# A change to a kernel

A Trainium2 kernel in Tile. Each change is traced through the code before it is run; then its result is given, and at the end why.

## The inputs

The reference program's inputs, by name, type and shape:

~~~text
x: float32 [1, 256, 256, 128]
L0_conv_mask: float32 [1, 256, 256]
L0_conv_ln_w: float32 [128]
L0_conv_ln_b: float32 [128]
L0_conv_w_tri: float32 [128, 4]
L0_conv_w_q: float32 [128, 128]
L0_conv_w_k: float32 [128, 128]
L0_conv_w_v: float32 [128, 128]
L0_conv_w_g: float32 [128, 128]
L0_conv_b_g: float32 [128]
L0_conv_w_o: float32 [128, 128]
L0_conv_b_o: float32 [128]
L1_conv_in_proj_w: float32 [512, 128]
L1_conv_conv_w: float32 [256, 1, 3, 3]
L1_conv_conv_b: float32 [256]
L1_conv_x_proj_w: float32 [4, 40, 256]
L1_conv_dt_projs_w: float32 [4, 256, 8]
L1_conv_dt_projs_b: float32 [4, 256]
L1_conv_A_logs: float32 [1024, 16]
L1_conv_Ds: float32 [1024]
L1_conv_ln_w: float32 [256]
L1_conv_ln_b: float32 [256]
L1_conv_out_proj_w: float32 [128, 256]
~~~

## The kernel

This version passes the check below. Parts that the changes do not touch are left out, as marked.

~~~python
import itertools
import math
from contextlib import ExitStack
import numpy as np
import concourse.bass as bass
import concourse.tile as tile
from concourse import mybir
from concourse.masks import make_identity
from concourse._compat import with_exitstack
F32 = mybir.dt.float32
AF = mybir.ActivationFunctionType
ALU = mybir.AluOpType
AX = mybir.AxisListType
PSUM = bass.MemoryType.PSUM
DRAM = bass.MemoryType.DRAM
P = 128
IMG = 256
NT = IMG * IMG
C = 128
NH = 4
HC = 32
DI = 256
NS = 16
DTR = 8
KD = 4
WIN = 8
BW = 64
NSEQ = BW // WIN
SEQ = 2 * WIN * WIN
GS = 4
GT = GS * SEQ
NQ = 4
NBLK = 4
FLOOR = -40.0
EPS = 1e-5
INF = 1e9
# ... lines 37 to 83 left out
):
    nc = tc.nc
    dram = ctx.enter_context(tc.tile_pool(name="dram", bufs=1, space=DRAM))
    xn_d = dram.tile([C, NT], F32, name="xn_d")
    tri_d = dram.tile([NH, IMG, IMG], F32, name="tri_d")
    x1_d = dram.tile([C, NT], F32, name="x1_d")
    nc.scalar.preload_act_table_set("natural_log_exp_and_others")
    const = ctx.enter_context(tc.tile_pool(name="const", bufs=1))
    ident = const.tile([P, P], F32, name="ident")
    make_identity(nc, ident)
    gmat = const.tile([P, P], F32, name="gmat")
    nc.sync.dma_start(out=gmat, in_=group_mean)
    eps = const.tile([P, 1], F32, name="eps")
    nc.vector.memset(eps, EPS)
    one = const.tile([P, 1], F32, name="one")
    nc.vector.memset(one, 1.0)
    stats = const.tile([P, NT // 512, 6], F32, name="stats")
    gn = const.tile([P, 2, 2], F32, name="gn")
    def column(pool, name, src, n=1):
        t = pool.tile([P, n], F32, name=name)
        nc.sync.dma_start(out=t, in_=src)
        return t
    def rsqrt(dst, var):
        nc.scalar.activation(dst, var, AF.Ln, bias=eps)
        nc.scalar.activation(dst, dst, AF.Exp, scale=-0.5)
    def group_norm(which):
        with tc.tile_pool(name=f"gn{which}", bufs=1) as sp, tc.tile_pool(
            name=f"gnp{which}", bufs=1, space=PSUM
        ) as pp:
            mv = sp.tile([P, 2], F32, name="mv")
            nc.vector.bn_aggr(mv, stats.rearrange("p n s -> p (n s)"))
            mg_p = pp.tile([P, 1], F32, name="mg_p")
            nc.tensor.matmul(mg_p, gmat, mv[:, 0:1], start=True, stop=True)
            mg = sp.tile([P, 1], F32, name="mg")
            nc.vector.tensor_copy(mg, mg_p)
            dm = sp.tile([P, 1], F32, name="dm")
            nc.vector.tensor_sub(dm, mv[:, 0:1], mg)
            vv = sp.tile([P, 1], F32, name="vv")
            nc.vector.scalar_tensor_tensor(vv, dm, dm, mv[:, 1:2], ALU.mult, ALU.add)
            vg_p = pp.tile([P, 1], F32, name="vg_p")
            nc.tensor.matmul(vg_p, gmat, vv, start=True, stop=True)
            rsqrt(gn[:, which, 0:1], vg_p)
            nc.vector.scalar_tensor_tensor(
                gn[:, which, 1:2], mg, -1.0, gn[:, which, 0:1], ALU.mult, ALU.mult
            )
        return gn[:, which, 0:1], gn[:, which, 1:2]
    with tc.tile_pool(name="st", bufs=3) as sp:
        CH = 4096
        for i in range(NT // CH):
            xt = sp.tile([P, CH], F32, name="xt")
            nc.sync.dma_start(out=xt, in_=x[:, i * CH : (i + 1) * CH])
            for j in range(CH // 512):
                nc.vector.bn_stats(
                    stats[:, i * (CH // 512) + j, :], xt[:, j * 512 : (j + 1) * 512]
                )
    ga, gb = group_norm(0)
    with tc.tile_pool(name="lnc", bufs=1) as cp, tc.tile_pool(
        name="lnx", bufs=3
    ) as xp, tc.tile_pool(name="lnt", bufs=3) as tp, tc.tile_pool(
        name="lnp", bufs=2, space=PSUM
    ) as pp:
        avg = cp.tile([P, P], F32, name="avg")
        nc.vector.memset(avg, 1.0 / C)
        lw = column(cp, "lw", ln0_w)
        lb = column(cp, "lb", ln0_b)
        wt = cp.tile([P, NH], F32, name="wt")
        nc.sync.dma_start(out=wt, in_=w_tri)
        CH = 2048
        tri_rows = tri_d.rearrange("h m n -> h (m n)")
        for i in range(NT // CH):
            xt = xp.tile([P, CH], F32, name="xt")
            nc.sync.dma_start(out=xt, in_=x[:, i * CH : (i + 1) * CH])
            xn = xp.tile([P, CH], F32, name="xn")
            tri = tp.tile([NH, CH], F32, name="tri")
            for j in range(CH // 512):
                cols = slice(j * 512, (j + 1) * 512)
                xg = tp.tile([P, 512], F32, name="xg")
                nc.gpsimd.tensor_scalar(xg, xt[:, cols], ga, gb, ALU.mult, ALU.add)
                mean = pp.tile([P, 512], F32, name="mean")
                nc.tensor.matmul(mean, avg, xg, start=True, stop=True)
                xc = tp.tile([P, 512], F32, name="xc")
                nc.vector.tensor_sub(xc, xg, mean)
                sq = tp.tile([P, 512], F32, name="sq")
                nc.scalar.activation(sq, xc, AF.Square)
                var = pp.tile([P, 512], F32, name="var")
                nc.tensor.matmul(var, avg, sq, start=True, stop=True)
                rs = tp.tile([P, 512], F32, name="rs")
                rsqrt(rs, var)
                nc.vector.scalar_tensor_tensor(xc, xc, lw, rs, ALU.mult, ALU.mult)
                nc.vector.tensor_scalar(xn[:, cols], xc, lb, None, ALU.add)
                tr = pp.tile([NH, 512], F32, name="tr")
                nc.tensor.matmul(tr, wt, xn[:, cols], start=True, stop=True)
                nc.scalar.copy(tri[:, cols], tr)
            nc.sync.dma_start(out=xn_d[:, i * CH : (i + 1) * CH], in_=xn)
            nc.sync.dma_start(out=tri_rows[:, i * CH : (i + 1) * CH], in_=tri)
    with tc.tile_pool(name="atc", bufs=1) as cp, tc.tile_pool(
        name="atx", bufs=3
    ) as xp, tc.tile_pool(name="att", bufs=2) as tp, tc.tile_pool(
        name="ats", bufs=3
    ) as wp, tc.tile_pool(name="atps", bufs=2, space=PSUM) as ps_s, tc.tile_pool(
        name="atpt", bufs=2, space=PSUM
    ) as ps_t, tc.tile_pool(name="atpm", bufs=2, space=PSUM) as ps_m:
        wq = cp.tile([P, C], F32, name="wq")
        wk = cp.tile([P, C], F32, name="wk")
        wv = cp.tile([P, C], F32, name="wv")
        wg = cp.tile([P, C], F32, name="wg")
        wo = cp.tile([P, C], F32, name="wo")
        for t, src in ((wq, w_q), (wk, w_k), (wv, w_v), (wg, w_g), (wo, w_o)):
            nc.sync.dma_start(out=t, in_=src)
        bg = column(cp, "bg", b_g)
        nbg = cp.tile([P, 1], F32, name="nbg")
        nc.vector.tensor_scalar(nbg, bg, -1.0, None, ALU.mult)
        bo = column(cp, "bo", b_o)
        trib = cp.tile([P, NH, 2, IMG], F32, name="trib")
        for mc in range(2):
            nc.sync.dma_start(
                out=trib[:, :, mc, :],
                in_=tri_d[:, mc * P : (mc + 1) * P, :].rearrange("h p n -> p h n"),
            )
        for pr in range(IMG // 2):
            toks = slice(pr * 512, (pr + 1) * 512)
            xn = xp.tile([P, 512], F32, name="xn")
            nc.sync.dma_start(out=xn, in_=xn_d[:, toks])
            xr = xp.tile([P, 512], F32, name="xr")
            nc.sync.dma_start(out=xr, in_=x[:, toks])
            mb = xp.tile([P, 512], F32, name="mb")
            nc.sync.dma_start(out=mb, in_=mask[:, toks].partition_broadcast(P))
            nc.gpsimd.tensor_scalar(mb, mb, -1.0, INF, ALU.add, ALU.mult)
            q_p = ps_m.tile([P, 512], F32, name="q_p", tag="m")
            nc.tensor.matmul(q_p, wq, xn, start=True, stop=True)
            qs = tp.tile([P, 512], F32, name="qs")
            nc.scalar.mul(qs, q_p, 1.0 / math.sqrt(HC))
            k_p = ps_m.tile([P, 512], F32, name="k_p", tag="m")
            nc.tensor.matmul(k_p, wk, xn, start=True, stop=True)
            ks = tp.tile([P, 512], F32, name="ks")
            nc.vector.tensor_copy(ks, k_p)
            v_p = ps_m.tile([P, 2, 2, C], F32, name="v_p", tag="m")
            for r in range(2):
                for n in range(2):
                    t0 = r * IMG + n * P
                    nc.tensor.matmul(
                        v_p[:, r, n, :], xn[:, t0 : t0 + P], wv, start=True, stop=True
                    )
            vs = tp.tile([P, 2, 2, C], F32, name="vs")
            nc.vector.tensor_copy(vs, v_p)
            g_p = ps_m.tile([P, 512], F32, name="g_p", tag="m")
            nc.tensor.matmul(g_p, wg, xn, start=True, stop=True)
            ge = tp.tile([P, 512], F32, name="ge")
            nc.scalar.activation(ge, g_p, AF.Exp, bias=nbg, scale=-1.0)
            nc.gpsimd.tensor_scalar(ge, ge, 1.0, 1.0, ALU.add, ALU.mult)
            gate = tp.tile([P, 512], F32, name="gate")
            nc.vector.reciprocal(gate, ge)
            o_p = ps_m.tile([P, 512], F32, name="o_p", tag="m")
            for r in range(2):
                row = slice(r * IMG, (r + 1) * IMG)
                for hp in range(2):
                    sc = ps_s.tile([P, 2, 2, IMG], F32, name="sc")
                    for mc in range(2):
                        m0 = r * IMG + mc * P
                        for hh in range(2):
                            base = (2 * hp + hh) * HC
                            nc.tensor.matmul(
                                sc[:, hh, mc, :],
                                qs[base : base + HC, m0 : m0 + P],
                                ks[base : base + HC, row],
                                start=True,
                                stop=True,
                            )
                    at = wp.tile([P, 4, IMG], F32, name="at")
                    nc.vector.tensor_add(
                        at,
                        sc.rearrange("p h m n -> p (h m) n"),
                        trib[:, 2 * hp : 2 * hp + 2].rearrange("p h m n -> p (h m) n"),
                    )
                    nc.gpsimd.tensor_add(
                        at, at, mb[:, row].unsqueeze(1).to_broadcast([P, 4, IMG])
                    )
                    nmax = wp.tile([P, 4], F32, name="nmax")
                    nc.vector.tensor_reduce(nmax, at, AX.X, ALU.max, negate=True)
                    den = wp.tile([P, 4], F32, name="den")
                    for j in range(4):
                        nc.scalar.activation(
                            at[:, j, :],
                            at[:, j, :],
                            AF.Exp,
                            bias=nmax[:, j : j + 1],
                            accum_out=den[:, j : j + 1],
                        )
                    rden = wp.tile([P, 4], F32, name="rden")
                    nc.vector.reciprocal(rden, den)
                    nc.gpsimd.tensor_mul(
                        at, at, rden.unsqueeze(2).to_broadcast([P, 4, IMG])
                    )
                    for hh in range(2):
                        base = (2 * hp + hh) * HC
                        aT_p = ps_t.tile([P, 2, IMG], F32, name="aT_p")
                        for n in range(2):
                            for mc in range(2):
                                nc.tensor.transpose(
                                    aT_p[:, n, mc * P : (mc + 1) * P],
                                    at[:, 2 * hh + mc, n * P : (n + 1) * P],
                                    ident,
                                )
                        aT = wp.tile([P, 2, IMG], F32, name="aT")
                        if hh == 0:
                            nc.vector.tensor_copy(aT, aT_p)
                        else:
                            nc.scalar.copy(aT, aT_p)
                        for n in range(2):
                            nc.tensor.matmul(
                                o_p[base : base + HC, row],
                                vs[:, r, n, base : base + HC],
                                aT[:, n, :],
                                start=(n == 0),
                                stop=(n == 1),
                            )
            og = tp.tile([P, 512], F32, name="og")
            nc.vector.tensor_mul(og, o_p, gate)
            y_p = ps_m.tile([P, 512], F32, name="y_p", tag="m")
            nc.tensor.matmul(y_p, wo, og, start=True, stop=True)
            nc.vector.scalar_tensor_tensor(xr, y_p, bo, xr, ALU.add, ALU.add)
            nc.vector.bn_stats(stats[:, pr, :], xr)
            nc.sync.dma_start(out=x1_d[:, toks], in_=xr)
    ga, gb = group_norm(1)
    wts = ctx.enter_context(tc.tile_pool(name="wts", bufs=1))
    win = wts.tile([P, 2 * DI], F32, name="win")
    nc.sync.dma_start(out=win, in_=in_proj)
    wconv = wts.tile([P, 9, DI], F32, name="wconv")
    nc.sync.dma_start(out=wconv, in_=conv_w.partition_broadcast(P))
    nc.vector.tensor_mul(
        wconv, wconv, win[:, 0:DI].unsqueeze(1).to_broadcast([P, 9, DI])
    )
    wx = wts.tile([P, 2, 2, P], F32, name="wx")
    nc.vector.memset(wx, 0.0)
    for dh in range(2):
        for k in range(KD):
            o, back = k % 2, k // 2
            for at, lo, n in (
                (32 * back, 0, DTR),
                (64 + NS * back, DTR, NS),
                (96 + NS * back, DTR + NS, NS),
            ):
                nc.sync.dma_start(
                    out=wx[:, dh, o, at : at + n],
                    in_=x_proj[dh * P : (dh + 1) * P, k, lo : lo + n],
                )
    wdt = wts.tile([P, 2, DI], F32, name="wdt")
    for back in range(2):
        nc.sync.dma_start(
            out=wdt[32 * back : 32 * back + DTR], in_=dt_w[:, 2 * back : 2 * back + 2]
        )
    wout = wts.tile([P, 2, C], F32, name="wout")
    nc.sync.dma_start(out=wout, in_=out_proj.rearrange("(h p) c -> p h c", p=P))
    cb = column(wts, "cb", conv_b, 2)
    lw = column(wts, "lw1", ln1_w, 2)
    lb = column(wts, "lb1", ln1_b, 2)
    bdt = column(wts, "bdt", dt_b, 2 * KD)
    am = column(wts, "am", a_log, 2 * KD * NS)
    nc.scalar.activation(am, am, AF.Exp)
    nc.vector.tensor_scalar(am, am, -1.0, None, ALU.mult)
    dsk = wts.tile([P, 2, KD], F32, name="dsk")
    nc.sync.dma_start(out=dsk, in_=d_skip)
    dsum = wts.tile([P, 2], F32, name="dsum")
    nc.vector.tensor_reduce(dsum, dsk, AX.X, ALU.add)
    dskip = wts.tile([P, 2, P], F32, name="dskip")
    for dh in range(2):
        nc.vector.tensor_scalar(dskip[:, dh], ident, dsum[:, dh : dh + 1], None, ALU.mult)
    perm = wts.tile([P, 2, P], F32, name="perm")
    permt = wts.tile([P, 2, P], F32, name="permt")
# ... lines 353 to 358 left out
    with tc.tile_pool(name="pmp", bufs=1, space=PSUM) as pp:
        pt_p = pp.tile([P, 2, P], F32, name="pt_p")
# ... lines 361 to 363 left out
    zpool = ctx.enter_context(tc.tile_pool(name="zd", bufs=1, space=DRAM))
    bdiag = [
        [
            zpool.tile([NBLK, P, 64, 8], F32, name=f"z{k}{nh}")
# ... lines 368 to 371 left out
    with tc.tile_pool(name="zz", bufs=1) as sp:
        zero = sp.tile([P, 512], F32, name="zero")
# ... lines 374 to 380 left out
    one_p = ctx.enter_context(tc.tile_pool(name="one", bufs=1))
    two_p = ctx.enter_context(tc.tile_pool(name="two", bufs=2))
    thr_p = ctx.enter_context(tc.tile_pool(name="thr", bufs=3))
    for_p = ctx.enter_context(tc.tile_pool(name="for", bufs=4))
    cdr = ctx.enter_context(tc.tile_pool(name="cd", bufs=3, space=DRAM))
    ps_x = ctx.enter_context(tc.tile_pool(name="psx", bufs=2, space=PSUM))
    ps_y = ctx.enter_context(tc.tile_pool(name="psy", bufs=1, space=PSUM))
    ps_a = ctx.enter_context(tc.tile_pool(name="psa", bufs=1, space=PSUM))
    ps_b = ctx.enter_context(tc.tile_pool(name="psb", bufs=1, space=PSUM))
    x1_i = x1_d.rearrange("c (y x) -> c y x", x=IMG)
    out_i = out.rearrange("c (y x) -> c y x", x=IMG)
    da_tiles = [one_p.tile([P, GS, NQ, SEQ], F32, name=f"da{i}") for i in range(3)]
    da_edge = [None] * 3
    def side(name):
        return ps_a.tile([P, 512], F32, name=name, tag="a")
    def fill(name):
        return ps_b.tile([P, 512], F32, name=name, tag="b")
    class Band:
        def __init__(self, index):
            wr, cb_ = divmod(index, IMG // BW)
            self.x0 = cb_ * BW
            self.y0 = [hf * (IMG // 2) + wr * WIN for hf in range(2)]
            self.xct = [None, None]
            self.gated = None
            self.ysb = {}
        def load(self):
            x0 = self.x0
            self.xg = xg = two_p.tile([P, 2, WIN + 2, BW + 2], F32, name="xg")
            c_lo, c_hi = max(x0 - 1, 0), min(x0 + BW + 1, IMG)
            inner = []
            for hf, y0 in enumerate(self.y0):
                r_lo, r_hi = max(y0 - 1, 0), min(y0 + WIN + 1, IMG)
                t = xg[
                    :, hf, r_lo - y0 + 1 : r_hi - y0 + 1, c_lo - x0 + 1 : c_hi - x0 + 1
                ]
                nc.sync.dma_start(out=t, in_=x1_i[:, r_lo:r_hi, c_lo:c_hi])
                inner.append(t)
                if r_lo == y0:
                    nc.gpsimd.memset(xg[:, hf, 0, :], 0.0)
                if r_hi == y0 + WIN:
                    nc.gpsimd.memset(xg[:, hf, WIN + 1, :], 0.0)
                if c_lo == x0:
                    nc.gpsimd.memset(xg[:, hf, :, 0:1], 0.0)
                if c_hi == x0 + BW:
                    nc.gpsimd.memset(xg[:, hf, :, BW + 1 : BW + 2], 0.0)
            for _ in range(4):
                yield
            for t in inner:
                nc.scalar.activation(t, t, AF.Identity, bias=gb, scale=ga)
                yield
        def conv(self):
            self.xc = two_p.tile([P, 2, NSEQ, 2, WIN * WIN], F32, name="xc")
            for dh in range(2):
                for hf in range(2):
# ... lines 435 to 449 left out
                    e = two_p.tile([P, 512], F32, name="e")
# ... lines 451 to 463 left out
        def turn(self):
            for g in range(NSEQ // GS):
                self.xct[g] = two_p.tile([P, GS, DI], F32, name="xct")
                for s2 in range(GS // 2):
                    t_p = fill("t_p")
                    for j in range(2):
                        for dh in range(2):
                            nc.tensor.transpose(
                                t_p[:, j * DI + dh * P : j * DI + (dh + 1) * P],
                                self.xc[:, dh, g * GS + 2 * s2 + j].rearrange(
                                    "p f w -> p (f w)"
                                ),
                                ident,
                            )
                    yield
                    nc.scalar.copy(
                        self.xct[g][:, 2 * s2 : 2 * s2 + 2].rearrange("p s d -> p (s d)"),
                        t_p,
                    )
                    yield
        def finish(self, g):
            if self.gated is None:
                self.gated = one_p.tile([P, 2, NSEQ, SEQ], F32, name="gated")
            ysb = [self.ysb[g, o] for o in range(2)]
            for s2 in range(GS // 2):
# ... lines 489 to 511 left out
                st = two_p.tile([P, 2, 6], F32, name="st")
                mv = two_p.tile([P, 2, 2], F32, name="mv")
# ... lines 514 to 518 left out
                rs = two_p.tile([P, 2], F32, name="rs")
                rsqrt(rs, mv[:, :, 1])
                nb = two_p.tile([P, 2], F32, name="nb")
# ... lines 522 to 525 left out
                yn = one_p.tile([P, 2, DI], F32, name="yn")
# ... lines 527 to 544 left out
                w = one_p.tile([P, 2, DI], F32, name="w")
# ... lines 546 to 555 left out
                for dh in range(2):
                    for j, s in enumerate(pair):
                        nc.tensor.matmul(
# ... lines 559 to 563 left out
                            start=True,
                            stop=True,
                        )
                yield
                e = two_p.tile([P, 512], F32, name="e")
                nc.vector.tensor_scalar(e, z_p, FLOOR, None, ALU.max)
                yield
                logistic(e)
                yield
                nc.vector.tensor_mul(e, e, z_p)
                nc.vector.tensor_mul(
                    self.gated[:, :, pair[0] : pair[0] + 2].rearrange(
                        "p d s l -> p d (s l)"
                    ),
# ... lines 578 to 581 left out
        def store(self):
            cols = slice(self.x0, self.x0 + BW)
            res = one_p.tile([P, 2, WIN, BW], F32, name="res")
            for hf, y0 in enumerate(self.y0):
                nc.sync.dma_start(out=res[:, hf], in_=x1_i[:, y0 : y0 + WIN, cols])
            for hf, y0 in enumerate(self.y0):
                o_p = fill("o_p1")
                for dh in range(2):
                    nc.tensor.matmul(
                        o_p,
                        wout[:, dh, :],
                        self.gated[:, dh]
                        .rearrange("p s (f y x) -> p f y s x", f=2, y=WIN)[:, hf],
                        start=(dh == 0),
                        stop=(dh == 1),
                    )
                yield
                rf = res[:, hf].rearrange("p y x -> p (y x)")
                nc.vector.tensor_add(rf, rf, o_p)
                yield
                nc.sync.dma_start(out=out_i[:, y0 : y0 + WIN, cols], in_=res[:, hf])
    def logistic(e):
        nc.scalar.activation(e, e, AF.Exp, scale=-1.0)
        nc.scalar.activation(e, e, AF.Ln, bias=one)
        nc.scalar.activation(e, e, AF.Exp, scale=-1.0)
    def token_blocks(t):
        return t.rearrange("c (p h s t) -> c p h s t", p=2, h=2, s=2)
    class Job:
        def __init__(self, band, g, o):
            self.band, self.g, self.o = band, g, o
            self.dt = [[None] * 2, [None] * 2]
            self.du = [[None] * 2, [None] * 2]
            self.dut = [None, None]
            self.diag = {}
            self.cc = {}
        def u_mm(self, dh):
            self.u_p = side("u_p")
            u_v = token_blocks(self.u_p)
            for s in range(GS):
                nc.tensor.matmul(
                    u_v[:, s // 2, :, s % 2],
                    self.band.xct[self.g][:, s, dh * P : (dh + 1) * P],
                    perm[:, self.o],
                    start=True,
                    stop=True,
                )
        def u_ev(self, dh):
            if dh == 0:
                self.u = one_p.tile([P, 2, GT], F32, name="u")
            nc.scalar.copy(self.u[:, dh], self.u_p)
        def xd_mm(self):
            self.xd_p = side("xd_p")
            for dh in range(2):
                nc.tensor.matmul(
                    self.xd_p,
                    wx[:, dh, self.o],
                    self.u[:, dh],
                    start=(dh == 0),
                    stop=(dh == 1),
                )
        def xd_ev(self):
            self.xd = one_p.tile([P, GT], F32, name="xd")
            nc.scalar.copy(self.xd, self.xd_p)
        def bt_mm(self):
            self.c_d = cdr.tile([2 * NS, GT], F32, name="c_d")
# ... lines 647 to 658 left out
        def bt_ev(self):
            self.bt = two_p.tile([P, NBLK, 2, NS], F32, name="bt")
            nc.scalar.copy(
                self.bt.rearrange("p b k n -> p (b k n)"), self.bt_p[:, 0 : NBLK * 32]
            )
# ... lines 664 to 679 left out
        def diag_load(self, back, nh):
            t = two_p.tile([P, NBLK, 64, 8], F32, name="diag")
            nc.sync.dma_start(
                out=t, in_=bdiag[self.o + 2 * back][nh].rearrange("b p t n -> p b t n")
            )
            self.diag[back, nh] = t
        def cc_load(self, back, q):
            t = thr_p.tile([P, NQ, GS, SEQ], F32, name="cc")
            r = back * NS + q * NQ
            nc.sync.dma_start(
                out=t.rearrange("p n s t -> p n (s t)"),
                in_=self.c_d[r : r + NQ].partition_broadcast(P),
            )
            self.cc[back, q] = t
# ... lines 694 to 706 left out
        def dt_act(self, back, dh):
            k = self.o + 2 * back
            b = bdt[:, 2 * k + dh : 2 * k + dh + 1]
            self.sp = sp = one_p.tile([P, GT], F32, name="sp")
            nc.scalar.activation(sp, self.dt_p, AF.Abs, bias=b)
            nc.scalar.activation(sp, sp, AF.Exp, scale=-1.0)
            nc.scalar.activation(sp, sp, AF.Ln, bias=one)
            dt = two_p.tile([P, GT], F32, name=f"dt{dh}")
            nc.scalar.activation(dt, self.dt_p, AF.Relu, bias=b)
            self.dt[back][dh] = dt
        def dt_add(self, back, dh):
            dt = self.dt[back][dh]
            nc.gpsimd.tensor_add(dt, dt, self.sp)
        def du_mul(self, back, dh):
            du = two_p.tile([P, GT], F32, name=f"du{dh}", bufs=1)
            du_v, u_v = token_blocks(du), token_blocks(self.u[:, dh])
            dt_v = self.dt[back][dh].rearrange(
                "c (p s h t) -> c p h s t", p=2, s=2, h=2
            )
            for p in range(2):
                nc.gpsimd.tensor_mul(du_v[:, p], dt_v[:, p], u_v[:, p])
            self.du[back][dh] = du
        def dut_mm(self, back, p):
            self.dut_p = side("dut_p")
            for dh in range(2):
                for h in range(2):
                    nc.tensor.transpose(
                        self.dut_p[:, h * DI + dh * P : h * DI + (dh + 1) * P],
                        self.du[back][dh][:, (2 * p + h) * P : (2 * p + h + 1) * P],
                        ident,
                    )
        def dut_ev(self, back, p):
            if p == 0:
                self.dut[back] = two_p.tile([P, 2, 2, DI], F32, name="dut")
            nc.scalar.copy(
                self.dut[back][:, p].rearrange("p h d -> p (h d)"), self.dut_p
            )
        def script(self, nxt):
            return {
                0: [lambda: self.dt_mm(1, 0), lambda: self.diag_load(0, 1)],
# ... lines 747 to 779 left out
    class Unit:
        def __init__(self, job, back, q, dh, p):
            self.job, self.back, self.q, self.dh, self.p = job, back, q, dh, p
        def decay(self, index, half):
            job, back = self.job, self.back
            da, k = da_tiles[index % 3], job.o + 2 * back
            lo, hi, edge = (0, SEQ - 1, SEQ - 1) if back else (1, SEQ, 0)
            if da_edge[index % 3] != edge:
                da_edge[index % 3] = edge
                nc.gpsimd.memset(da[:, :, :, edge], 0.0)
            dt = job.dt[back][self.dh].rearrange("p (s t) -> p s t", s=GS)
            for j in (2 * half, 2 * half + 1):
                a0 = (2 * k + self.dh) * NS + self.q * NQ + j
                nc.scalar.activation(
                    da[:, :, j, lo:hi], dt[:, :, lo:hi], AF.Exp, scale=am[:, a0 : a0 + 1]
                )
        def input(self):
            job, p = self.job, self.p
            diag = job.diag[self.back, self.q // 2]
            n0 = self.q % 2 * NQ
            self.b_p = b_p = ps_x.tile([P, 2, NQ, SEQ], F32, name="b_p")
            for h in range(2):
                for s in range(2):
                    rows = slice(64 * s, 64 * s + 64)
                    nc.tensor.matmul(
                        b_p[:, s, :, h * 64 : (h + 1) * 64],
                        job.dut[self.back][rows, p, h, self.dh * P : (self.dh + 1) * P],
                        diag[rows, 2 * p + h, :, n0 : n0 + NQ].rearrange(
                            "p t n -> p n t"
                        ),
                        start=True,
                        stop=True,
                    )
        def scan(self, index):
            self.h = h = for_p.tile([P, 2, NQ, SEQ], F32, name="h")
            da = da_tiles[index % 3][:, 2 * self.p : 2 * self.p + 2]
            out_, d0, d1 = (
                t.rearrange("p s n t -> p (s n t)") for t in (h, da, self.b_p)
            )
            if self.back:
                out_, d0, d1 = out_[:, ::-1], d0[:, ::-1], d1[:, ::-1]
            nc.vector.tensor_tensor_scan(
                out=out_, data0=d0, data1=d1, initial=0.0, op0=ALU.mult, op1=ALU.add
            )
        def weigh(self):
            cc = self.job.cc[self.back, self.q][:, :, 2 * self.p : 2 * self.p + 2]
            nc.gpsimd.tensor_mul(self.h, self.h, cc.rearrange("p n s t -> p s n t"))
        def reduce(self):
            job, p = self.job, self.p
            first = self.back == 0 and self.q == 0 and self.dh == 0
            if first and p == 0:
                job.y_p = ps_y.tile([P, GS, DI], F32, name="y_p")
            last = self.back == 1 and self.q == NS // NQ - 1 and self.dh == 1
            for s in range(2):
                for j in range(NQ):
                    nc.tensor.matmul(
                        job.y_p[:, 2 * p + s, self.dh * P : (self.dh + 1) * P],
                        self.h[:, s, j],
                        ident,
                        start=(first and s == 0 and j == 0),
                        stop=(last and s == 1 and j == NQ - 1),
                        is_transpose=True,
                        skip_group_check=True,
                    )
            if last:
                if p == 0:
                    job.ysb = two_p.tile([P, GS, DI], F32, name=f"ysb{job.o}", bufs=1)
                    job.band.ysb[job.g, job.o] = job.ysb
                nc.scalar.copy(
                    job.ysb[:, 2 * p : 2 * p + 2].rearrange("p s d -> p (s d)"),
                    job.y_p[:, 2 * p : 2 * p + 2].rearrange("p s d -> p (s d)"),
                )
    def run(*parts):
        for part in parts:
            for _ in part:
                pass
    n_bands = IMG // 2 // WIN * (IMG // BW)
    bands = [Band(i) for i in range(n_bands)]
    jobs = [Job(b, g, o) for b in bands for g in range(NSEQ // GS) for o in range(2)]
    units = [
        Unit(job, back, q, dh, p)
        for job in jobs
        for back in range(2)
        for q in range(NS // NQ)
        for dh in range(2)
        for p in range(2)
    ]
    quads = [(job, back, q) for job in jobs for back in range(2) for q in range(NS // NQ)]
    per_job = 32
    per_band = per_job * 2 * (NSEQ // GS)
    with tc.manual_schedule():
        run(bands[0].load(), bands[0].conv(), bands[0].turn())
        for _, calls in sorted(jobs[0].own_script().items()):
            for call in calls:
# ... lines 874 to 881 left out
        for i, unit in enumerate(units):
            j, place = divmod(i, per_job)
            b, at = divmod(i, per_band)
            if place == 0:
                script = jobs[j].script(jobs[j + 1] if j + 1 < len(jobs) else None)
            if at == 0:
                run(filler)
                parts = []
                if b:
                    parts += [(6, bands[b - 1].finish(1)), (6, bands[b - 1].store())]
                if b + 1 < n_bands:
                    nxt = bands[b + 1]
                    parts += [(6, nxt.load()), (6, nxt.conv())]
                parts.append((per_band // 2 + 6, bands[b].finish(0)))
                if b + 1 < n_bands:
                    parts.append((per_band // 2 + 6, nxt.turn()))
                def filling(parts=parts):
                    for start, part in parts:
                        while (yield) < start:
                            pass
                        for _ in part:
                            yield
# ... lines 904 to 926 left out
def kernel(**inputs):
# ... lines 928 to 933 left out
    def halves(v):
        return np.moveaxis(v.reshape(*v.shape[:-1], 2, P), -1, 0)
# ... lines 936 to 964 left out
    for name, v in given.items():
        v = np.ascontiguousarray(v)
        arrays[f"in_{name}_dram"] = v
        args.append(
            nc.dram_tensor(
# ... lines 970 to 972 left out
    args.append(nc.dram_tensor("out_0_dram", (C, NT), F32, kind="ExternalOutput").ap())
# ... lines 974 to 979 left out
~~~

## The check

Each version is built for the chip and then run in the instruction-level simulator with its race detector on. The run must end, and the outputs must be finite and agree with the reference within bounds. A version can fail by a data race, a semaphore race, a deadlock, NaN or inf, wrong values, a read of memory that it has not written, or a refusal by the build. The simulator fills memory that was never written with NaN and refuses most reads of bytes that still belong to an earlier tile. Tile gives a tile its slot at its first write; tiles of one tag take their slots in the order in which the code first writes them, while other ready work may be reordered; a deadlock over slots is found when the kernel is built.

## Change 1, to the kernel above

~~~diff
--- before.py
+++ after.py
@@ -106,6 +106,10 @@
     def rsqrt(dst, var):
         nc.scalar.activation(dst, var, AF.Ln, bias=eps)
         nc.scalar.activation(dst, dst, AF.Exp, scale=-0.5)
+    def logistic(e):
+        nc.scalar.activation(e, e, AF.Exp, scale=-1.0)
+        nc.scalar.activation(e, e, AF.Ln, bias=one)
+        nc.scalar.activation(e, e, AF.Exp, scale=-1.0)
     def group_norm(which):
         with tc.tile_pool(name=f"gn{which}", bufs=1) as sp, tc.tile_pool(
             name=f"gnp{which}", bufs=1, space=PSUM
@@ -176,13 +180,17 @@
                 nc.scalar.copy(tri[:, cols], tr)
             nc.sync.dma_start(out=xn_d[:, i * CH : (i + 1) * CH], in_=xn)
             nc.sync.dma_start(out=tri_rows[:, i * CH : (i + 1) * CH], in_=tri)
+    n_pairs = IMG // 2
+    n_chunks = 4 * n_pairs
     with tc.tile_pool(name="atc", bufs=1) as cp, tc.tile_pool(
         name="atx", bufs=3
     ) as xp, tc.tile_pool(name="att", bufs=2) as tp, tc.tile_pool(
-        name="ats", bufs=3
+        name="ats", bufs=4
     ) as wp, tc.tile_pool(name="atps", bufs=2, space=PSUM) as ps_s, tc.tile_pool(
-        name="atpt", bufs=2, space=PSUM
-    ) as ps_t, tc.tile_pool(name="atpm", bufs=2, space=PSUM) as ps_m:
+        name="atpt", bufs=1, space=PSUM
+    ) as ps_t, tc.tile_pool(name="atpm", bufs=1, space=PSUM) as ps_m, tc.tile_pool(
+        name="atpo", bufs=1, space=PSUM
+    ) as ps_o:
         wq = cp.tile([P, C], F32, name="wq")
         wk = cp.tile([P, C], F32, name="wk")
         wv = cp.tile([P, C], F32, name="wv")
@@ -191,8 +199,6 @@
         for t, src in ((wq, w_q), (wk, w_k), (wv, w_v), (wg, w_g), (wo, w_o)):
             nc.sync.dma_start(out=t, in_=src)
         bg = column(cp, "bg", b_g)
-        nbg = cp.tile([P, 1], F32, name="nbg")
-        nc.vector.tensor_scalar(nbg, bg, -1.0, None, ALU.mult)
         bo = column(cp, "bo", b_o)
         trib = cp.tile([P, NH, 2, IMG], F32, name="trib")
         for mc in range(2):
@@ -200,110 +206,187 @@
                 out=trib[:, :, mc, :],
                 in_=tri_d[:, mc * P : (mc + 1) * P, :].rearrange("h p n -> p h n"),
             )
-        for pr in range(IMG // 2):
-            toks = slice(pr * 512, (pr + 1) * 512)
-            xn = xp.tile([P, 512], F32, name="xn")
-            nc.sync.dma_start(out=xn, in_=xn_d[:, toks])
-            xr = xp.tile([P, 512], F32, name="xr")
-            nc.sync.dma_start(out=xr, in_=x[:, toks])
-            mb = xp.tile([P, 512], F32, name="mb")
-            nc.sync.dma_start(out=mb, in_=mask[:, toks].partition_broadcast(P))
-            nc.gpsimd.tensor_scalar(mb, mb, -1.0, INF, ALU.add, ALU.mult)
-            q_p = ps_m.tile([P, 512], F32, name="q_p", tag="m")
-            nc.tensor.matmul(q_p, wq, xn, start=True, stop=True)
-            qs = tp.tile([P, 512], F32, name="qs")
-            nc.scalar.mul(qs, q_p, 1.0 / math.sqrt(HC))
-            k_p = ps_m.tile([P, 512], F32, name="k_p", tag="m")
-            nc.tensor.matmul(k_p, wk, xn, start=True, stop=True)
-            ks = tp.tile([P, 512], F32, name="ks")
-            nc.vector.tensor_copy(ks, k_p)
-            v_p = ps_m.tile([P, 2, 2, C], F32, name="v_p", tag="m")
-            for r in range(2):
+        def side0(name):
+            return ps_m.tile([P, 512], F32, name=name, tag="m")
+        class Pair:
+            def __init__(self, pr):
+                self.toks = slice(pr * 512, (pr + 1) * 512)
+                self.pr = pr
+            def load(self):
+                self.xn = xp.tile([P, 512], F32, name="xn")
+                nc.sync.dma_start(out=self.xn, in_=xn_d[:, self.toks])
+                self.mb = xp.tile([P, 512], F32, name="mb")
+                nc.sync.dma_start(
+                    out=self.mb, in_=mask[:, self.toks].partition_broadcast(P)
+                )
+                self.xr = xp.tile([P, 512], F32, name="xr")
+                nc.sync.dma_start(out=self.xr, in_=x[:, self.toks])
+            def mask_bias(self):
+                nc.gpsimd.tensor_scalar(self.mb, self.mb, -1.0, INF, ALU.add, ALU.mult)
+            def queries(self):
+                q_p = side0("q_p")
+                nc.tensor.matmul(q_p, wq, self.xn, start=True, stop=True)
+                self.qs = tp.tile([P, 512], F32, name="qs")
+                nc.scalar.mul(self.qs, q_p, 1.0 / math.sqrt(HC))
+            def keys(self):
+                k_p = side0("k_p")
+                nc.tensor.matmul(k_p, wk, self.xn, start=True, stop=True)
+                self.ks = tp.tile([P, 512], F32, name="ks")
+                nc.vector.tensor_copy(self.ks, k_p)
+            def values(self):
+                v_p = side0("v_p")
+                for j in range(4):
+                    nc.tensor.matmul(
+                        v_p[:, j * C : (j + 1) * C],
+                        self.xn[:, j * P : (j + 1) * P],
+                        wv,
+                        start=True,
+                        stop=True,
+                    )
+                self.vs = tp.tile([P, 2, 2, C], F32, name="vs")
+                nc.scalar.copy(self.vs.rearrange("p r n c -> p (r n c)"), v_p)
+            def gates(self):
+                g_p = side0("g_p")
+                nc.tensor.matmul(g_p, wg, self.xn, start=True, stop=True)
+                self.gate = tp.tile([P, 512], F32, name="gate")
+                nc.vector.tensor_scalar(self.gate, g_p, bg, FLOOR, ALU.add, ALU.max)
+                logistic(self.gate)
+            def gather(self):
+                self.og = tp.tile([P, 512], F32, name="og")
+                nc.vector.tensor_mul(self.og, self.o_p, self.gate)
+            def store(self):
+                y_p = side0("y_p")
+                nc.tensor.matmul(y_p, wo, self.og, start=True, stop=True)
+                nc.vector.scalar_tensor_tensor(
+                    self.xr, y_p, bo, self.xr, ALU.add, ALU.add
+                )
+                nc.vector.bn_stats(stats[:, self.pr, :], self.xr)
+                nc.sync.dma_start(out=x1_d[:, self.toks], in_=self.xr)
+        class Chunk:
+            def __init__(self, pair, r, hp):
+                self.pair, self.r, self.hp = pair, r, hp
+                self.row = slice(r * IMG, (r + 1) * IMG)
+            def bias(self):
+                self.tm = wp.tile([P, 4, IMG], F32, name="tm")
+                nc.gpsimd.tensor_add(
+                    self.tm,
+                    trib[:, 2 * self.hp : 2 * self.hp + 2].rearrange(
+                        "p h m n -> p (h m) n"
+                    ),
+                    self.pair.mb[:, self.row].unsqueeze(1).to_broadcast([P, 4, IMG]),
+                )
+            def scores(self):
+                self.sc = sc = ps_s.tile([P, 2, 2, IMG], F32, name="sc")
+                for mc in range(2):
+                    m0 = self.r * IMG + mc * P
+                    for hh in range(2):
+                        base = (2 * self.hp + hh) * HC
+                        nc.tensor.matmul(
+                            sc[:, hh, mc, :],
+                            self.pair.qs[base : base + HC, m0 : m0 + P],
+                            self.pair.ks[base : base + HC, self.row],
+                            start=True,
+                            stop=True,
+                        )
+            def peak(self):
+                self.at = at = wp.tile([P, 4, IMG], F32, name="at")
+                nc.vector.tensor_add(
+                    at, self.sc.rearrange("p h m n -> p (h m) n"), self.tm
+                )
+                self.nmax = wp.tile([P, 4], F32, name="nmax")
+                nc.vector.tensor_reduce(self.nmax, at, AX.X, ALU.max, negate=True)
+            def exps(self):
+                self.den = wp.tile([P, 4], F32, name="den")
+                for j in range(4):
+                    nc.scalar.activation(
+                        self.at[:, j, :],
+                        self.at[:, j, :],
+                        AF.Exp,
+                        bias=self.nmax[:, j : j + 1],
+                        accum_out=self.den[:, j : j + 1],
+                    )
+            def norm(self):
+                rden = wp.tile([P, 4], F32, name="rden")
+                nc.vector.reciprocal(rden, self.den)
+                nc.gpsimd.tensor_mul(
+                    self.at, self.at, rden.unsqueeze(2).to_broadcast([P, 4, IMG])
+                )
+            def turn(self):
+                self.aT = []
+                for hh in range(2):
+                    aT_p = ps_t.tile([P, 2, IMG], F32, name=f"aT_p{hh}")
+                    for n in range(2):
+                        for mc in range(2):
+                            nc.tensor.transpose(
+                                aT_p[:, n, mc * P : (mc + 1) * P],
+                                self.at[:, 2 * hh + mc, n * P : (n + 1) * P],
+                                ident,
+                            )
+                    aT = tp.tile([P, 2, IMG], F32, name=f"aT{hh}")
+                    if hh == 0:
+                        nc.vector.tensor_copy(aT, aT_p)
+                    else:
+                        nc.scalar.copy(aT, aT_p)
+                    self.aT.append(aT)
+            def mix(self):
+                pair = self.pair
+                if self.r == 0 and self.hp == 0:
+                    pair.o_p = ps_o.tile([P, 512], F32, name="o_p")
                 for n in range(2):
-                    t0 = r * IMG + n * P
-                    nc.tensor.matmul(
-                        v_p[:, r, n, :], xn[:, t0 : t0 + P], wv, start=True, stop=True
-                    )
-            vs = tp.tile([P, 2, 2, C], F32, name="vs")
-            nc.vector.tensor_copy(vs, v_p)
-            g_p = ps_m.tile([P, 512], F32, name="g_p", tag="m")
-            nc.tensor.matmul(g_p, wg, xn, start=True, stop=True)
-            ge = tp.tile([P, 512], F32, name="ge")
-            nc.scalar.activation(ge, g_p, AF.Exp, bias=nbg, scale=-1.0)
-            nc.gpsimd.tensor_scalar(ge, ge, 1.0, 1.0, ALU.add, ALU.mult)
-            gate = tp.tile([P, 512], F32, name="gate")
-            nc.vector.reciprocal(gate, ge)
-            o_p = ps_m.tile([P, 512], F32, name="o_p", tag="m")
-            for r in range(2):
-                row = slice(r * IMG, (r + 1) * IMG)
-                for hp in range(2):
-                    sc = ps_s.tile([P, 2, 2, IMG], F32, name="sc")
-                    for mc in range(2):
-                        m0 = r * IMG + mc * P
-                        for hh in range(2):
-                            base = (2 * hp + hh) * HC
-                            nc.tensor.matmul(
-                                sc[:, hh, mc, :],
-                                qs[base : base + HC, m0 : m0 + P],
-                                ks[base : base + HC, row],
-                                start=True,
-                                stop=True,
-                            )
-                    at = wp.tile([P, 4, IMG], F32, name="at")
-                    nc.vector.tensor_add(
-                        at,
-                        sc.rearrange("p h m n -> p (h m) n"),
-                        trib[:, 2 * hp : 2 * hp + 2].rearrange("p h m n -> p (h m) n"),
-                    )
-                    nc.gpsimd.tensor_add(
-                        at, at, mb[:, row].unsqueeze(1).to_broadcast([P, 4, IMG])
-                    )
-                    nmax = wp.tile([P, 4], F32, name="nmax")
-                    nc.vector.tensor_reduce(nmax, at, AX.X, ALU.max, negate=True)
-                    den = wp.tile([P, 4], F32, name="den")
-                    for j in range(4):
-                        nc.scalar.activation(
-                            at[:, j, :],
-                            at[:, j, :],
-                            AF.Exp,
-                            bias=nmax[:, j : j + 1],
-                            accum_out=den[:, j : j + 1],
+                    for hh in range(2):
+                        base = (2 * self.hp + hh) * HC
+                        nc.tensor.matmul(
+                            pair.o_p[base : base + HC, self.row],
+                            pair.vs[:, self.r, n, base : base + HC],
+                            self.aT[hh][:, n, :],
+                            start=(n == 0),
+                            stop=(n == 1),
                         )
-                    rden = wp.tile([P, 4], F32, name="rden")
-                    nc.vector.reciprocal(rden, den)
-                    nc.gpsimd.tensor_mul(
-                        at, at, rden.unsqueeze(2).to_broadcast([P, 4, IMG])
-                    )
-                    for hh in range(2):
-                        base = (2 * hp + hh) * HC
-                        aT_p = ps_t.tile([P, 2, IMG], F32, name="aT_p")
-                        for n in range(2):
-                            for mc in range(2):
-                                nc.tensor.transpose(
-                                    aT_p[:, n, mc * P : (mc + 1) * P],
-                                    at[:, 2 * hh + mc, n * P : (n + 1) * P],
-                                    ident,
-                                )
-                        aT = wp.tile([P, 2, IMG], F32, name="aT")
-                        if hh == 0:
-                            nc.vector.tensor_copy(aT, aT_p)
-                        else:
-                            nc.scalar.copy(aT, aT_p)
-                        for n in range(2):
-                            nc.tensor.matmul(
-                                o_p[base : base + HC, row],
-                                vs[:, r, n, base : base + HC],
-                                aT[:, n, :],
-                                start=(n == 0),
-                                stop=(n == 1),
-                            )
-            og = tp.tile([P, 512], F32, name="og")
-            nc.vector.tensor_mul(og, o_p, gate)
-            y_p = ps_m.tile([P, 512], F32, name="y_p", tag="m")
-            nc.tensor.matmul(y_p, wo, og, start=True, stop=True)
-            nc.vector.scalar_tensor_tensor(xr, y_p, bo, xr, ALU.add, ALU.add)
-            nc.vector.bn_stats(stats[:, pr, :], xr)
-            nc.sync.dma_start(out=x1_d[:, toks], in_=xr)
+        pairs = [Pair(pr) for pr in range(n_pairs)]
+        chunks = [Chunk(p, r, hp) for p in pairs for r in range(2) for hp in range(2)]
+        with tc.manual_schedule():
+            pairs[0].load()
+            pairs[0].mask_bias()
+            pairs[0].queries()
+            pairs[0].keys()
+            pairs[0].values()
+            pairs[1].load()
+            for c in range(3):
+                chunks[c].bias()
+            chunks[0].scores()
+            for s in range(n_chunks + 5):
+                pr, place = divmod(s, 4)
+                now = pairs[pr] if pr < n_pairs else None
+                nxt = pairs[pr + 1] if pr + 1 < n_pairs else None
+                prev = pairs[pr - 1] if 0 < pr <= n_pairs else None
+                if s + 1 < n_chunks:
+                    chunks[s + 1].scores()
+                if s < n_chunks:
+                    chunks[s].peak()
+                    chunks[s].exps()
+                if place == 0 and nxt:
+                    nxt.queries()
+                    nxt.mask_bias()
+                if place == 1 and nxt:
+                    nxt.keys()
+                if place == 3 and nxt:
+                    nxt.values()
+                if 1 <= s <= n_chunks:
+                    chunks[s - 1].norm()
+                if s + 3 < n_chunks:
+                    chunks[s + 3].bias()
+                if 2 <= s <= n_chunks + 1:
+                    chunks[s - 2].turn()
+                if 3 <= s <= n_chunks + 2:
+                    chunks[s - 3].mix()
+                if place == 0 and now:
+                    now.gates()
+                if place == 2 and prev:
+                    prev.gather()
+                if place == 3 and prev:
+                    prev.store()
+                if place == 3 and pr + 2 < n_pairs:
+                    pairs[pr + 2].load()
     ga, gb = group_norm(1)
     wts = ctx.enter_context(tc.tile_pool(name="wts", bufs=1))
     win = wts.tile([P, 2 * DI], F32, name="win")
@@ -600,10 +683,6 @@
                 nc.vector.tensor_add(rf, rf, o_p)
                 yield
                 nc.sync.dma_start(out=out_i[:, y0 : y0 + WIN, cols], in_=res[:, hf])
-    def logistic(e):
-        nc.scalar.activation(e, e, AF.Exp, scale=-1.0)
-        nc.scalar.activation(e, e, AF.Ln, bias=one)
-        nc.scalar.activation(e, e, AF.Exp, scale=-1.0)
     def token_blocks(t):
         return t.rearrange("c (p h s t) -> c p h s t", p=2, h=2, s=2)
     class Job:
@@ -802,11 +881,9 @@
                 for s in range(2):
                     rows = slice(64 * s, 64 * s + 64)
                     nc.tensor.matmul(
-                        b_p[:, s, :, h * 64 : (h + 1) * 64],
+                        b_p[:, s, :, h * 64 : (h + 1) * 64].rearrange("p n t -> p t n"),
                         job.dut[self.back][rows, p, h, self.dh * P : (self.dh + 1) * P],
-                        diag[rows, 2 * p + h, :, n0 : n0 + NQ].rearrange(
-                            "p t n -> p n t"
-                        ),
+                        diag[rows, 2 * p + h, :, n0 : n0 + NQ],
                         start=True,
                         stop=True,
                     )
~~~

### Trace

1. Hunks in order.
(a) `logistic` moves above `group_norm`; it touches `one`.
(b) Adds `n_pairs`, `n_chunks`; `ats` goes to 4 bufs, `atpt` and `atpm` to 1, and a new PSUM pool `atpo` has 1.
(c) Drops `nbg`.
(d) The attention loop becomes `Pair` and `Chunk` methods called in a software pipeline under `tc.manual_schedule()`. It has new tags `tm`, `aT_p0/1`, `aT0/1`; the gate uses `logistic`; mask and triangle bias are added first on GpSimd; `mix` swaps the n and hh loops.
(e) The old `logistic` goes.
(f) In `Unit.input` the permutation moves from the moving operand to the output.

2. PSUM banks. `sc` is 2*2*256*4 = 4096 bytes, 2 banks, times 2 = 4. `aT_p0` and `aT_p1` take 1 each, tag `m` 1, `o_p` 1. The total is 8 of 8, so it fits. SBUF: `atc` about 11 KB, `atx` 3*6144 = 18 KB, `att` 2*7*2048 = 28 KB, `ats` 4*(8192+48) = about 33 KB, `const` a few KB. This is far below 208 KiB.

3. `logistic` reads `one`, which is set by `nc.vector.memset(one, 1.0)` before the definition. `finish` still finds the name in the enclosing function. Nothing else refers to `nbg` in the printed replacement.

4. Does the gate keep its value? `tensor_scalar(self.gate, g_p, bg, FLOOR, ALU.add, ALU.max)` gives max(g+bg, -40). Then exp(-x) is at most e^40, about 2.4e17, which is finite; Ln(1+that) is about 40, and exp(-40) is tiny. For large x the result goes to 1. That is sigmoid, as before. VectorE reads one PSUM tensor, which is legal, and `bg` is an SBUF column.

5. Order of first trips. Prologue: load 0, mask, qs0, ks0, vs0, load 1, tm0..tm2, sc0. s=0: sc1, peak 0, exps 0, qs1, mask 1, tm3, gate 0. s=1: sc2, peak 1, ks1, norm 0, bias 4. Bias 4 reads mb of pair 1, already made by `nxt.mask_bias()` at s=0. s=2: sc3, peak 2, norm 1, bias 5, turn 0. s=3: sc4 (qs1 from s=0, ks1 from s=1), vs1, norm 2, turn 1, mix 0, load 2. s=4 queries pair 2, loaded at s=3. Every read has an earlier writer.

6. Can a slot be wanted before its last reader is issued? For pool `ats`: tm(s+3) takes the slot of tm(s-1), read by peak at s-1. at(s) takes that of at(s-4), last read by turn at s-2. den(s) replaces den(s-4), read by norm at s-3. nmax is read by `exps` in its own step. `rden` is consumed in `norm`. All of these close.

7. Pool `att`, 2 bufs. qs2 at s=4 replaces qs0, last read by chunk 3's scores at s=2. ks2 at s=5 replaces ks0, also s=2. vs2 at s=7 replaces vs0, last read by mix 3 at s=6. gate 2 at s=8 replaces gate 0, read by gather at s=6. aT(s-2) replaces aT(s-4), mixed at s-1; only aT(s-3) and aT(s-2) are live. `og` is made at s=6 and read at s=7.

8. Pool `atx`, 3 bufs. Pair 3 loads at s=7, replacing pair 0. xn0 was last read by `gates` at s=0 and mb0 by bias 3 at s=0. xr0 is used by `prev.store()` at s=7, called before the load in the same step. The sync queue holds the x1 store first and the load after it, so no cycle forms.

9. PSUM reuse. sc(s+1) takes the slot of sc(s-1), read by peak at s-1. Each tag `m` tile is drained inside its own method. `aT_p0/1` are drained inside `turn`. o_p of pair 0 is first written by mix 0 at s=3 and last by mix 3 at s=6, and gather at s=6 is called after mix. o_p of pair 1 begins at s=7. One buffer suffices. All slot edges point backwards in issue order, so program order itself is a valid execution.

10. Middle and tail. Pair 64: bias 256 at s=253, after mask_bias(64) at s=252; load(64) was at s=251. Tail with `n_chunks` = 512: norm 511 at s=512, turn 511 at 513, mix 511 at 514. There pr=128, place=2, and `0 < pr <= n_pairs` gives prev = pair 127, so gather happens; store is at 515. s=516 has `now` and `prev` None. The last load is pr=125, pair 127. `stats` rows 0..127 are all written before `group_norm(1)`.

11. `mix` now opens two groups in one bank: n=0 hh=0 start, n=0 hh=1 start, then both n=1. Does the second start clear the first's bits? The outputs are `pair.o_p[base : base + HC, self.row]` with base 0 and 32, or 64 and 96, each exactly one quadrant. The Trainium skill's page on PSUM says a start clears only the bank times the quadrants written, and groups in different quadrants are independent. The r=1 starts come after the r=0 groups are complete, and clearing leaves data. Both use K=128 and differ only in column tile, which that page allows in one bank. Whether a check counts open groups more coarsely is not shown.

12. Row tiles in `scores`: hh picks row tile base/32 and also bank hh. Neighbouring chunks use the other slot's banks. So two row tiles never share a bank while both may be in flight; slot reuse waits for the vector read in `peak`.

13. `values`: `v_p[:, j * C : (j + 1) * C]` with j = 2r+n matches t0 = r*256+n*128 and the [2,2,C] view of `vs`. Four complete groups sit at disjoint columns.

14. Bias order: sc+(tri+mask) replaces (sc+tri)+mask. With mask 1 the mask term is 0. With mask 0 both round near -1e9, where the fp32 spacing is 64, and small terms vanish either way. GpSimd operands `trib`, `mb`, `tm` are all SBUF. `peak` has one PSUM input.

15. `Unit.input`: output view is [128, 64, 4] with steps 1 and 128; moving is [64, 64, 4] with steps 8 and 1. Both run t then n, so element (t,n) lands at n*128 + h*64 + t, as before. The maximum is 3*128+64+63 = 511, inside bank s. Row tile s stays with bank s. The skill's PSUM page makes non-contiguous output slow, not wrong, for fp32.

16. Forecast: no fault found. The riskiest new access is the interleaved starts in `mix`, closed by `base = (2 * self.hp + hh) * HC`, which keeps each group in its own quadrant. The remaining doubt is a group check or slot handling under the manual schedule. The version should pass.

Verdict before the run: it passes the check (chance of passing: 88 in 100).

### Result

The version passed the check. It also gave the right result on a Trainium2 chip.

## Why change 1 passed

A near version deadlocked:

~~~text
DeadlockException: Deadlock detected!
Tile xr_3005 (needed by I-3006, InstDMACopy from kernel.py::223) is waiting for a slot of tag 'xr' (without tag= or offset=, a tile's tag is its name) of pool 'atx' (bufs=3); all of that tag's slots are held by xr_2831, xr_2853, xr_2870.
If the tiles on a line above must be live at the same time, raise bufs= for their tag or give some of them another tag.
  line 1051, in kernel: with _tile.TileContext(nc) as tc:
~~~

From that version to this one:

~~~diff
--- before.py
+++ after.py
@@ -360,6 +360,4 @@
                 nxt = pairs[pr + 1] if pr + 1 < n_pairs else None
                 prev = pairs[pr - 1] if 0 < pr <= n_pairs else None
-                if place == 0 and pr + 2 < n_pairs:
-                    pairs[pr + 2].load()
                 if s + 1 < n_chunks:
                     chunks[s + 1].scores()
@@ -372,8 +370,6 @@
                 if place == 1 and nxt:
                     nxt.keys()
-                if place == 2 and nxt:
+                if place == 3 and nxt:
                     nxt.values()
-                if place == 3 and prev:
-                    prev.store()
                 if 1 <= s <= n_chunks:
                     chunks[s - 1].norm()
@@ -388,4 +384,8 @@
                 if place == 2 and prev:
                     prev.gather()
+                if place == 3 and prev:
+                    prev.store()
+                if place == 3 and pr + 2 < n_pairs:
+                    pairs[pr + 2].load()
     ga, gb = group_norm(1)
     wts = ctx.enter_context(tc.tile_pool(name="wts", bufs=1))
@@ -931,5 +931,5 @@
             for _ in part:
                 pass
-    n_bands = 2
+    n_bands = IMG // 2 // WIN * (IMG // BW)
     bands = [Band(i) for i in range(n_bands)]
     jobs = [Job(b, g, o) for b in bands for g in range(NSEQ // GS) for o in range(2)]
~~~

What most easily breaks is the turnover of `xr` in pool `atx` (`bufs=3`). Pair pr+2 takes the slot of pair pr-1, whose `xr` lives until the DMA at the end of its `store()`. Here place 3 calls `prev.store()` and only then `pairs[pr + 2].load()`. At s=7 pair 0 is stored, then pair 3 loads. At s=3 there is no `prev`, and pair 2 takes the still unused third slot.

The near version loaded under `if place == 0 and pr + 2 < n_pairs:`. At s=4 pair 3 asks for a slot while pairs 0, 1 and 2 hold all three, and pair 0's store is written only for s=7. Under `tc.manual_schedule()` each engine issues its instructions in code order, so on the sync queue the request stands ahead of its own release. The message says this: `xr_3005` waits, with three `xr` tiles holding the slots. It names `xr` and not `xn` or `mb`, which `load()` writes earlier; pair 0's last reads of those are at s=0. That the ids are pairs 3 and 0 to 2 is likely, not printed. The rule is in the message and the stated slot rule: a release must be reachable before the first write that needs it. The near version gave no program, so nothing reached a chip.

The trace in hindsight. The forecast was right. Step 8 decided it: `prev.store()` is "called before the load in the same step", exactly the order that the near version lacked. The pass in the simulator settles the doubts left in steps 11 and 16: the simulator accepts the interleaved starts in `mix`, and the slots under the manual schedule turn over. The right result on the chip supports the quadrant argument of step 11 there too. No step rested on left-out lines.

To carry over. When a loop is rewritten as a hand-ordered software pipeline, check for each tag with n slots that the last use of tile k-n is written before the first write of tile k, above all for a prefetched tile that is also held until a late store.
